# A change to a kernel

A Trainium2 kernel in raw Bass. Each change is traced through the code before it is run; then its result is given, and at the end why.

## The inputs

From the reference program:

~~~python
kernel_name = 'mk_lm_tower_d1_tok_ids512_r4_1aec15'
~~~

The reference program's inputs, by name, type and shape:

~~~text
x: int32 [8, 256]
fside_BSS_pre_trace: float32 [8, 256, 256]
fside_BSS_post_trace: float32 [8, 256, 256]
fside_BSS_attention: float32 [8, 256, 256]
L0_tok_latent_pre_weight: float32 [1, 256, 256]
L0_tok_latent_post_weight: float32 [1, 256, 256]
L0_tok_latent_pre_tau_s: float32 [1, 256, 256]
L0_tok_latent_post_tau_s: float32 [1, 256, 256]
L0_tok_v_w: float32 [128, 256]
L0_tok_v_b: float32 [128]
L0_attn_W_qkvb: float32 [1544, 128]
L0_attn_W_o: float32 [128, 512]
L0_attn_ln_g: float32 [128]
L0_attn_ln_b: float32 [128]
L0_ffn_and_w1: float32 [160, 160]
L0_ffn_and_b1: float32 [160]
L0_ffn_and_w2: float32 [160, 160]
L0_ffn_and_b2: float32 [160]
L0_ffn_or_w1: float32 [160, 160]
L0_ffn_or_b1: float32 [160]
L0_ffn_or_w2: float32 [160, 160]
L0_ffn_or_b2: float32 [160]
L0_ffn_xor_w1: float32 [160, 160]
L0_ffn_xor_b1: float32 [160]
L0_ffn_xor_w2: float32 [160, 160]
L0_ffn_xor_b2: float32 [160]
~~~

## The kernel

This version passes the check below. Parts that the changes do not touch are left out, as marked.

~~~python
from contextlib import ExitStack
import numpy as np
import concourse.bass as bass
from concourse import mybir
F32 = mybir.dt.float32
I32 = mybir.dt.int32
ALU = mybir.AluOpType
ACT = mybir.ActivationFunctionType
AX_X = mybir.AxisListType.X
P = 128
STEPS = 8
NEUR = 256
E = 128
HEADS, DH = 8, 64
NT = STEPS * NEUR // P
NPT = P // STEPS
HALVES = NEUR // P
SB = 2
CH = STEPS // SB
FEAT = 2 * 2 * DH
XW = 2 * DH + 2
QW = 4
NQ = P // 32
COMP = 2 * HEADS * STEPS + 3 * HEADS
OFF_SUM, OFF_BETA = 2 * HEADS * STEPS, 2 * HEADS * STEPS + 2 * HEADS
GE = 160
HID = 3 * GE
GIN = 8
DT = 0.001
EPS = 1e-5
ROUND = 12582912.0
C_ID, C_M16, C_M4, C_CAUS, C_RAMP, C_IOTA, C_STRI = 0, 128, 144, 148, 212, 276, 292
C_ALL = 356
PAIRS = NT // 2
ROWS_AHEAD = 4
GROUPS = NT // 4
BACK_LINKS = 24
def av(t, off, *dims, parts=P, p0=0):
    a = t[:]
    step = a.ap[0][0]
    return bass.AP(a.tensor, a.offset + p0 * step + off, [[step, parts]] + [list(d) for d in dims])
def build(nc, spk_rows, spk_cols, pre, post, att, wpre, wpost, tpre, tpost, vwT, vb, wqkvT, woT, lng, lnb,
          w1, w2, b2, consts, out):
    ctx = ExitStack()
    with ctx:
        def sb(name, shape, dt=F32):
            return ctx.enter_context(nc.sbuf_tensor(name, shape, dt))
        def sem(name):
            return ctx.enter_context(nc.semaphore(name))
        cst = sb("cst", [P, C_ALL])
        X = sb("X", [P, 2, 2 * HEADS * XW])
# ... lines 52 to 60 left out
        F = sb("F", [P, 2, 2 * HEADS * FEAT])
# ... lines 62 to 69 left out
        gam = sb("gam", [P, E])
# ... lines 71 to 74 left out
        hb_tok = sb("hb_tok", [P, NT * E])
# ... lines 76 to 78 left out
        mv = sb("mv", [P, 2, 4, 2])
        veps = sb("veps", [P, 2, 4])
        rstd = sb("rstd", [P, 2, 4])
        mhalf = sb("mhalf", [P, 4])
        xs = sb("xs", [P, 2, P])
        FT = sb("FT", [P, HEADS, 2, 2, P])
# ... lines 85 to 90 left out
        gn = sb("gn", [P, STEPS * HEADS * STEPS])
        an = sb("an", [P, STEPS * HEADS * STEPS])
        inv = sb("inv", [P, STEPS * HEADS * STEPS])
        prod = sb("prod", [P, HEADS * STEPS * STEPS])
        nn = sb("nn", [P, STEPS * HEADS * STEPS])
        den = sb("den", [P, STEPS * HEADS])
        wc = sb("wc", [P, STEPS * HEADS * STEPS])
# ... lines 98 to 101 left out
        vs = F_flat[:, 0:2048].rearrange("p (w u n) -> p w u n", w=2, u=2)
        oT = F_flat[:, 2048:4096].rearrange("p (w u c t) -> p w u c t", w=2, u=2, c=4)
        junk = F_flat[:, 4096:4096 + 12 * GE].rearrange("p (n e) -> p n e", e=GE)
        xa = sb("xa", [P, 2 * E])
        xn = sb("xn", [P, 2 * E])
        h2 = sb("h2", [P, 2, 2 * E])
        z = sb("z", [P, 2, 2 * E])
        fin = sb("fin", [P, 2, 2 * E])
        bits = sb("bits", [P, 2 * 64])
        top = sb("top", [P, 8])
        rem = sb("rem", [P, 8])
        U = sb("U", [P, 2, 2, GIN])
        UT = sb("UT", [GIN, 2, 2, P])
        w1s = sb("w1s", [GIN, 2, HID])
        w2s = sb("w2s", [P, HID])
        b2s = sb("b2s", [P, 3])
        opm = sb("opm", [P, 2, 2, 3])
        nop = sb("nop", [P, 2, 3])
        anyop = sb("anyop", [P, 2])
        act2 = sb("act2", [P, 2, 2])
        y = sb("y", [P, 12])
        res = sb("res", [P, 4])
        hot = sb("hot", [P, 64])
        comp_d = nc.dram_tensor("comp_scratch", (NT * P, COMP), F32, kind="Internal").ap()
        w_d = nc.dram_tensor("w_scratch", (NT * P, HEADS * STEPS), F32, kind="Internal").ap()
        pqk = ctx.enter_context(nc.psum_tensor("pqk", [P, 1024], F32))
        pv = ctx.enter_context(nc.psum_tensor("pv", [P, 512], F32))
        ptr = ctx.enter_context(nc.psum_tensor("ptr", [P, 2, 512], F32))
        pgr = ctx.enter_context(nc.psum_tensor("pgr", [P, 2, 512], F32))
        pms = ctx.enter_context(nc.psum_tensor("pms", [P, 512], F32))
        ident = cst[:, C_ID:C_ID + P]
        pback = [pms, pv]
        phid = [pqk[:], pgr[:].rearrange("p u n -> p (u n)")]
# ... lines 135 to 139 left out
        s_dve = sem("vector_step")
# ... lines 141 to 155 left out
        s_bvar, s_brstd = sem("back_variance"), sem("back_rstd")
        s_u, s_ut, s_uts = sem("mlp_in_ready"), sem("mlp_in_transposed"), sem("mlp_in_evacuated")
        s_hid, s_mlp = sem("hidden_ready"), sem("hidden_used")
        s_res, s_out = sem("result_ready"), [sem("result_stored0"), sem("result_stored1")]
        s_settled = sem("wait_carried")
        block = ctx.enter_context(nc.Block())
        def settled(eng):
            eng.sem_inc(s_settled, 1)
        @block.sync
        def _(sp):
            for credit_of, n in ((s_anew, 2), (s_atr, 2), (s_aev, 2), (s_hev, 2), (s_htr, 2), (s_htok, 2), (s_v, 2),
                                 (s_relu, 1), (s_vev, 1), (s_f, 32), (s_ftr, 16), (s_fev, 2), (s_comp, 2),
                                 (s_cout[0], 16), (s_cout[1], 16), (s_hb, 1), (s_xT, 1),
                                 (s_oT, 3), (s_y, 3), (s_oTs, 2), (s_wexp, 3), (s_xa, 2), (s_hid, 3), (s_ut, 2),
                                 (s_uts, 2), (s_mlp, 2), (s_out[0], 32), (s_out[1], 32)):
                sp.sem_inc(credit_of, n)
            sp.dma_start(lat[:, 2, :], tpre.rearrange("(f p) j -> p f j", p=P)).then_inc(s_tau, 16)
            sp.dma_start(lat[:, 3, :], tpost.rearrange("(f p) j -> p f j", p=P)).then_inc(s_tau, 16)
# ... lines 174 to 183 left out
            def store_blocks(t, u):
                sp.wait_ge(s_comp, t + (1 + 2))
                settled(sp)
                sp.wait_ge(s_vev, t + (1 + 1))
                settled(sp)
                sp.dma_start(comp_d[bass.ds(t * P, P), :], comp[:, u, :]).then_inc(s_cout[u], 16)
            def by_neuron(dram, hf):
                return dram[hf * (NT * P // 2):(hf + 1) * (NT * P // 2), :].rearrange("(p s) c -> p (s c)", s=STEPS)
            for hf in range(HALVES):
# ... lines 193 to 199 left out
                sp.dma_start(cc[:], by_neuron(comp_d, hf)).then_inc(s_cin, 16)
            def store_mix_weights(hf):
                sp.wait_ge(s_wc, hf + 1)
                sp.dma_start(by_neuron(w_d, hf), wc[:]).then_inc(s_wout, 16)
                sp.wait_ge(s_wout, 16 * (hf + 1))
            def load(p, w):
                sp.wait_ge(s_wexp, p * 2 + 1)
                settled(sp)
                sp.wait_ge(s_oT, p * 2 + 1)
                settled(sp)
                for u in range(2):
                    sp.dma_start(wt[:, w, u, :], w_d[bass.ds((p * 2 + u) * P, P), :]).then_inc(s_bload[w], 16)
                    sp.dma_start(vs[:, w, u, :], av(vst, (p * 2 + u) * 512, [1, 512])).then_inc(s_bload[w], 16)
            def store(p, w):
                sp.wait_ge(s_res, p + 1)
                settled(sp)
                for u in range(2):
                    sp.dma_start(out[:, bass.ds((p * 2 + u) * NPT, NPT), :].rearrange("t i e -> i t e"),
                                 fin[:, w, u * E:(u + 1) * E]).then_inc(s_out[w], 16)
            sp.wait_ge(s_f, 32 + 16 * NT)
            sp.wait_ge(s_ftr, 16 + 8 * NT)
            store_mix_weights(0)
            for p in range(3):
                load(p, p % 2)
            for p in range(PAIRS):
                if p + 3 == PAIRS // 2:
                    store_mix_weights(1)
                if p + 3 < PAIRS:
                    load(p + 3, (p + 3) % 2)
                store(p, p % 2)
            for w in range(2):
                sp.wait_ge(s_out[w], 32 + 16 * PAIRS)
        @block.gpsimd
        def _(pool):
            pool.dma_start(spk_i, spk_rows.partition_broadcast(P)).then_inc(s_spk, 16)
            pool.dma_start(col_i[:], spk_cols.rearrange("(f p) b -> p f b", p=P)).then_inc(s_spk, 16)
            pool.dma_start(cst[:], consts).then_inc(s_cst, 16)
            pool.dma_start(vw[:], vwT.rearrange("(c p) e -> p c e", p=P)).then_inc(s_w, 16)
            pool.dma_start(vbias[:], vb).then_inc(s_w, 16)
            pool.dma_start(wqkv[:], wqkvT).then_inc(s_w, 16)
            pool.dma_start(wo[:], woT.rearrange("(c p) e -> p c e", p=P)).then_inc(s_w, 16)
            pool.dma_start(gam[:], lng.partition_broadcast(P)).then_inc(s_w, 16)
            pool.dma_start(bet[:], lnb.partition_broadcast(P)).then_inc(s_w, 16)
            pool.dma_start(w1s[:], w1.rearrange("r k n -> k r n")).then_inc(s_w, 16)
            pool.dma_start(w2s[:], w2.partition_broadcast(P)).then_inc(s_w, 16)
            pool.dma_start(b2s[:], b2.partition_broadcast(P)).then_inc(s_w, 16)
            pool.wait_ge(s_lat, 1)
            with pool.Fori(0, HALVES) as hf:
# ... lines 248 to 266 left out
            with pool.Fori(0, 2) as m:
                g0 = m * 2
                for u in range(2):
                    pool.wait_ge(s_var, g0 + (u + 1))
                    nc.gpsimd.tensor_tensor(rstd[:, u, :], veps[:, u, :], mhalf[:], ALU.pow).then_inc(s_rstd, 1)
                    nc.gpsimd.tensor_tensor(av(hb_tok, (g0 + u) * 512, [E, 4], [1, E]),
                                            h_st[:, u, :].rearrange("p (t e) -> p t e", e=E),
                                            av(bet, 0, [0, 4], [1, E]), ALU.add).then_inc(s_hb, 1)
            def expand(p, w, u):
                if u == 0:
                    pool.wait_ge(s_bload[w], (p - w) * 32 + 64)
                    pool.wait_ge(s_oT, p * 2 + 1)
                nc.gpsimd.tensor_tensor(wexp[:, w, u].rearrange("p h (i t) -> p h i t", t=STEPS),
                                        av(wt, (2 * w + u) * 64, [STEPS, HEADS], [0, NPT], [1, STEPS]),
                                        av(cst, C_M16, [0, HEADS], [1, NPT], [0, STEPS]),
                                        ALU.mult).then_inc(s_wexp, 1)
            def power(p, n):
                pool.wait_ge(s_bvar, p * 2 + (n + 1))
                nc.gpsimd.tensor_tensor(rstd[:, n, 0:2], veps[:, n, 0:2], mhalf[:, 0:2], ALU.pow).then_inc(s_brstd, 1)
            for p in range(2):
                expand(p, p, 0)
# ... lines 288 to 299 left out
        def _(act):
# ... lines 301 to 315 left out
            def evacuate_h(g):
                act.wait_ge(s_hmm, g + 1)
                act.wait_ge(s_htr, g + 1)
                nc.scalar.activation(hT[:, g % 2, :], pgr[:, g % 2, :], ACT.Identity,
                                     bias=vbias[:]).then_inc(s_hev, 1)
            def keep_x(g):
                u = g % 2
                act.wait_ge(s_x, g + 1)
                nc.scalar.activation(av(x_tok, g * 512, [1, 512]), x_st[:, u, :], ACT.Copy)
                act.wait_ge(s_xtr, g + 1)
                nc.scalar.activation(av(xT, g * 512, [1, 512]), pqk[:, u * 512:(u + 1) * 512],
                                     ACT.Copy).then_inc(s_xT, 1)
# ... lines 328 to 332 left out
            def stage(t, u):
                act.wait_ge(s_v, t + 1)
                nc.scalar.activation(xs[:, u, :], av(xT, t * P, [1, P]), ACT.Copy).then_inc(s_xs, 1)
            def evacuate_qkv(t, u):
# ... lines 337 to 352 left out
                yield
            def evacuate_features(t, between=iter(())):
                for h in range(HEADS):
                    act.wait_ge(s_ftr, t * 8 + (16 + h + 1))
                    nc.scalar.activation(FT[:, h].rearrange("p r q t -> p (r q t)"), ptr[:, h % 2, :],
                                         ACT.Copy).then_inc(s_fev, 1)
                    next(between, None)
# ... lines 360 to 371 left out
            def evacuate_out(p, w):
                for u in range(2):
                    act.wait_ge(s_oT, p * 2 + (u + 1 + 3))
                    act.wait_ge(s_y, p * 2 + 1)
                    nc.scalar.activation(oT[:, w, u].rearrange("p c t -> p (c t)"), ptr[:, u, :],
                                         ACT.Copy).then_inc(s_oTs, 1)
            def evacuate_mlp_in(p, w):
                act.wait_ge(s_ut, p + (1 + 2))
                act.wait_ge(s_hid, p * 2 + 1)
                nc.scalar.activation(UT[:, w].rearrange("k u t -> k (u t)"), pback[w][0:GIN, 2 * P:4 * P],
                                     ACT.Copy).then_inc(s_uts, 1)
            evacuate_out(0, 0)
            with act.Fori(0, PAIRS // 2 - 1) as m:
# ... lines 385 to 390 left out
        @block.vector
        def _(dve):
            count = [0, 0]
            def link(ins):
                ins.then_inc(s_dve, 1)
                count[1] += 1
                dve.wait_ge(s_dve, count[0] + count[1])
            nc.vector.memset(mhalf[:], -0.5)
            nc.vector.memset(U[:], 1.0)
            dve.wait_ge(s_spk, 32)
# ... lines 401 to 405 left out
            link(nc.vector.tensor_scalar(lat[:, 0:2, :], lat[:, 0:2, :], DT, None, ALU.mult))
            nc.vector.memset(rstd[:], 0.0).then_inc(s_lat, 1)
            before = count[1]
            with dve.Fori(0, HALVES) as hf:
                for k in range(CH):
# ... lines 411 to 414 left out
                    dve.wait_ge(s_pre, c + 1)
                    def halves(out_, in0, col, in1, in0_fixed=None, op=ALU.add):
                        for b in range(SB):
                            js = slice(b * NEUR, (b + 1) * NEUR)
                            last = nc.vector.scalar_tensor_tensor(
                                out_[:, js], in0_fixed if in0_fixed is not None else in0[:, js],
                                av(col, hf * STEPS + SB * k + b, [1, 1]), in1[:, js], ALU.mult, op)
                        return last
# ... lines 423 to 434 left out
            def h_statistics(g):
                u = g % 2
                dve.wait_ge(s_htr, g + (1 + 2))
                dve.wait_ge(s_hb, max(g, 1))
                nc.vector.tensor_copy(h_st[:, u, :], ptr[:, u, :])
                for t in range(4):
# ... lines 441 to 445 left out
                link(last)
                nc.vector.tensor_scalar(veps[:, u, :], mv[:, u, :, 1], EPS, None, ALU.add).then_inc(s_var, 1)
            def h_normalise(g):
                u = g % 2
                dve.wait_ge(s_rstd, g + 1)
                dve.wait_ge(s_xT, max(g, 1))
                for t in range(4):
                    last = nc.vector.tensor_scalar(x_st[:, u, t * E:(t + 1) * E], h_st[:, u, t * E:(t + 1) * E],
                                                   mv[:, u, t, 0:1], rstd[:, u, t:t + 1], ALU.subtract, ALU.mult)
                last.then_inc(s_x, 1)
# ... lines 456 to 460 left out
            def features(t, u):
                dve.wait_ge(s_relu, t + (1 + 1))
                dve.wait_ge(s_ftr, t * 8 + 8)
                dve.wait_ge(s_cout[u], (t - u) * 8 + 16)
                for j in range(2 * HEADS):
                    base = u * 2 * HEADS * XW + j * XW
                    nc.vector.scalar_tensor_tensor(
                        F[:, u, j * FEAT:(j + 1) * FEAT].rearrange("p (r d) -> p r d", r=2),
                        av(X, base + 2, [0, 2], [1, 2 * DH]), 1.0, av(X, base, [1, 2], [1, 2 * DH]),
                        ALU.mult, ALU.mult,
                        accum_out=comp[:, u, OFF_SUM + j:OFF_SUM + j + 1]).then_inc(s_f, 1)
            def blocks(t, u):
                dve.wait_ge(s_comp, t + 2)
                dve.wait_ge(s_gram, t + 1)
                link(nc.vector.tensor_tensor(gmask[:].rearrange("p (j i t) -> p j i t", i=QW, t=STEPS),
                                             pgr[:, u, :].rearrange("p (j i t) -> p j i t", i=QW, t=STEPS),
                                             av(cst, C_M4, [0, 2 * HEADS], [1, QW], [0, STEPS]), ALU.mult))
                nc.vector.tensor_reduce(comp[:, u, 0:OFF_SUM].rearrange("p (j t) -> p j t", t=STEPS),
                                        av(gmask, 0, [32, 2 * HEADS], [1, STEPS], [STEPS, QW]), AX_X,
                                        ALU.add).then_inc(s_comp, 1)
            T3 = STEPS * HEADS
            def solve_setup(hf):
                if hf:
                    dve.wait_ge(s_wc, hf)
                nc.vector.memset(nn[:], 0.0)
                link(nc.vector.memset(inv[:], 0.0))
                nc.vector.memset(av(inv, 0, [65, STEPS], [8, HEADS]), 1.0)
                dve.wait_ge(s_cin, hf * 16 + 16)
                ccv = cc[:].rearrange("p (s c) -> p s c", c=COMP)
                nc.vector.reciprocal(rsum[:], ccv[:, :, OFF_SUM:OFF_BETA])
                link(nc.vector.tensor_scalar(beta[:], ccv[:, :, OFF_BETA:COMP], 1.0, None, ALU.add))
                rk = av(rsum, 0, [0, STEPS], [2, HEADS], [2 * HEADS, STEPS])
                gv = gn[:].rearrange("p (t h s) -> p t h s", t=STEPS, h=HEADS)
                an_v = an[:].rearrange("p (t h s) -> p t h s", t=STEPS, h=HEADS)
                nc.vector.reciprocal(beta[:], beta[:])
                nc.vector.tensor_tensor(gv, av(cc, 0, [1, STEPS], [16, HEADS], [COMP, STEPS]), rk, ALU.mult)
                link(nc.vector.tensor_tensor(an_v, av(cc, 8, [1, STEPS], [16, HEADS], [COMP, STEPS]), rk, ALU.mult))
                nc.vector.tensor_tensor(bk[:], beta[:], av(rsum, 0, [2 * HEADS, STEPS], [2, HEADS]),
                                        ALU.mult).then_inc(s_cused, 1)
                link(nc.vector.tensor_tensor(an_v, an_v, av(rsum, 1, [2 * HEADS, STEPS], [2, HEADS], [0, STEPS]),
                                             ALU.mult))
                nc.vector.tensor_tensor(gv, gv, av(bk, 0, [HEADS, STEPS], [1, HEADS], [0, STEPS]), ALU.mult)
                link(nc.vector.tensor_tensor(an_v, an_v, av(cst, C_CAUS, [STEPS, STEPS], [0, HEADS], [1, STEPS]),
                                             ALU.mult))
                link(nc.vector.tensor_tensor(gv, gv, av(cst, C_STRI, [STEPS, STEPS], [0, HEADS], [1, STEPS]),
                                             ALU.mult))
                nc.vector.memset(av(gn, 0, [65, STEPS], [8, HEADS]), -1.0)
                link(nc.vector.tensor_reduce(den[:], an[:].rearrange("p (a s) -> p a s", s=STEPS), AX_X, ALU.add))
                link(nc.vector.tensor_scalar(den[:], den[:], EPS, None, ALU.add))
                link(nc.vector.reciprocal(den[:], den[:]))
                link(nc.vector.tensor_scalar(den[:], den[:], float(DH) ** -0.5, None, ALU.mult))
            def row(dst, coef, t, n, negate):
                pr_ = av(prod, 0, [n * n, HEADS], [n, n], [1, n])
                link(nc.vector.tensor_tensor(pr_, av(inv, 0, [8, HEADS], [1, n], [T3, n]),
                                             av(coef, t * T3, [8, HEADS], [0, n], [1, n]), ALU.mult))
                link(nc.vector.tensor_reduce(av(dst, t * T3, [8, HEADS], [1, n]), pr_, AX_X, ALU.add,
                                             negate=negate))
            def solve_rows(t, n):
                row(inv, gn, t, n, True)
                row(nn, an, t, n, False)
            def solve_end(hf):
                if hf:
                    dve.wait_ge(s_wout, 16 * hf)
                link(nc.vector.tensor_tensor(nn[:].rearrange("p (a u) -> p a u", u=STEPS),
                                             nn[:].rearrange("p (a u) -> p a u", u=STEPS),
                                             av(den, 0, [1, STEPS * HEADS], [0, STEPS]), ALU.mult))
                nc.vector.tensor_tensor(wc[:].rearrange("p (u h t) -> p u h t", u=STEPS, h=HEADS),
                                        av(nn, 0, [1, STEPS], [8, HEADS], [T3, STEPS]),
                                        av(beta, 0, [HEADS, STEPS], [1, HEADS], [0, STEPS]),
                                        ALU.mult).then_inc(s_wc, 1)
            def looped(passes, links):
                assert count[1] - before == links, count[1] - before
                count[:] = [0, before + passes * links]
            HT = NT // 2
# ... lines 535 to 545 left out
            solve_setup(0)
            before = count[1]
            with dve.Fori(0, HT // 2 - 1) as m:
                count[0] = m * 10
                for u in range(2):
                    features(m * 2 + (HT + 2 + u), u)
                    blocks(m * 2 + (HT + 1 + u), 1 - u)
                    solve_rows(m * 2 + u, STEPS)
            looped(HT // 2 - 1, 10)
            blocks(NT - 1, 1)
            for t in range(STEPS - 2, STEPS):
                solve_rows(t, t + 1)
            solve_end(0)
            def w2v(t):
                return t.rearrange("p (u e) -> p u e", u=2)
            def stats(src, n):
                for u in range(2):
                    last = nc.vector.bn_stats(stat[:, u, :], src[:, u * E:(u + 1) * E])
                link(last)
                settled(dve)
                for u in range(2):
                    last = nc.vector.bn_aggr(mv[:, n, u, :], stat[:, u, :])
                link(last)
                nc.vector.tensor_scalar(veps[:, n, 0:2], mv[:, n, 0:2, 1], EPS, None, ALU.add).then_inc(s_bvar, 1)
            def normalise(src, dst, p, n):
                dve.wait_ge(s_brstd, p * 2 + (n + 1))
                for u in range(2):
                    last = nc.vector.tensor_scalar(dst[:, u * E:(u + 1) * E], src[:, u * E:(u + 1) * E],
                                                   mv[:, n, u, 0:1], rstd[:, n, u:u + 1], ALU.subtract, ALU.mult)
                link(last)
            def residual(p, w):
                dve.wait_ge(s_y, p * 2 + (2 + 3))
                nc.vector.tensor_tensor(xa[:], av(x_tok, p * 2 * E, [1, 2 * E]), pback[w][:, 0:2 * E],
                                        ALU.add).then_inc(s_xa, 1)
                dve.wait_ge(s_xa, p + (1 + 2))
                stats(xa, 0)
            def second_norm(p, w):
                normalise(xa, xn, p, 0)
                link(nc.vector.tensor_tensor(w2v(xn[:]), w2v(xn[:]), av(gam, 0, [0, 2], [1, E]), ALU.mult))
                link(nc.vector.tensor_tensor(h2[:, w], xn[:], av(hb_tok, p * 2 * E, [1, 2 * E]), ALU.add))
                stats(h2[:, w], 1)
            def mlp_inputs(p, w):
                normalise(h2[:, w], z[:, w], p, 1)
                zw = w * 2 * E
                link(nc.vector.scalar_tensor_tensor(w2v(bits[:]), av(z, zw + 16, [E, 2], [1, 64]), 0.5,
                                                    av(cst, C_RAMP, [0, 2], [1, 64]), ALU.is_gt, ALU.mult))
                link(nc.vector.tensor_reduce(top[:], bits[:].rearrange("p (n b) -> p n b", b=16), AX_X, ALU.max))
                link(nc.vector.tensor_scalar(rem[:], top[:], -1.0, 16.0, ALU.mult, ALU.add))
                dve.wait_ge(s_ut, p + 1)
                nc.vector.scalar_tensor_tensor(U[:, w, :, 0:4], top[:].rearrange("p (u n) -> p u n", u=2), 0.0,
                                               rem[:].rearrange("p (u n) -> p u n", u=2), ALU.is_gt, ALU.mult)
                nc.vector.tensor_copy(U[:, w, :, 4:7], av(z, zw + 1, [E, 2], [1, 3])).then_inc(s_u, 1)
                om = opm[:, w]
                link(nc.vector.tensor_scalar(om, av(z, zw + 1, [E, 2], [1, 3]), 0.5, None, ALU.is_gt))
                nc.vector.tensor_reduce(anyop[:], om, AX_X, ALU.max)
                link(nc.vector.tensor_scalar(nop[:], om, -1.0, 1.0, ALU.mult, ALU.add))
                nc.vector.tensor_tensor(om[:, :, 1], om[:, :, 1], nop[:, :, 0], ALU.mult)
                nc.vector.tensor_tensor(om[:, :, 2], nop[:, :, 0], nop[:, :, 1], ALU.mult)
                link(nc.vector.tensor_scalar(act2[:, w], av(z, zw, [E, 2]), 0.5, 2.0, ALU.is_ge, ALU.mult))
                link(nc.vector.tensor_tensor(act2[:, w], act2[:, w], anyop[:], ALU.mult))
            def second_layer(p, u):
                dve.wait_ge(s_hid, p * 2 + (u + 1 + 3))
                for r in range(2):
                    for op in range(3):
                        last = nc.vector.scalar_tensor_tensor(
                            junk[:, u * 6 + r * 3 + op, :], phid[u][:, r * 512 + op * GE:r * 512 + (op + 1) * GE], 0.0,
                            w2s[:, op * GE:(op + 1) * GE], ALU.max, ALU.mult,
                            accum_out=y[:, u * 6 + r * 3 + op:u * 6 + r * 3 + op + 1])
                last.then_inc(s_mlp, 1)
            def finish(p, w):
                zw = w * 2 * E
                dve.wait_ge(s_mlp, p * 2 + (2 + 2))
                link(nc.vector.tensor_tensor(y[:].rearrange("p (a o) -> p a o", o=3),
                                             y[:].rearrange("p (a o) -> p a o", o=3),
                                             av(b2s, 0, [0, 4], [1, 3]), ALU.add))
                link(nc.vector.tensor_tensor(y[:].rearrange("p (u r o) -> p u r o", r=2, o=3),
                                             y[:].rearrange("p (u r o) -> p u r o", r=2, o=3),
                                             av(opm, w * 6, [3, 2], [0, 2], [1, 3]), ALU.mult))
                link(nc.vector.tensor_reduce(res[:], y[:].rearrange("p (a o) -> p a o", o=3), AX_X, ALU.add))
                link(nc.vector.tensor_scalar(res[:], res[:], -1.0, 16.0, ALU.max, ALU.min))
                link(nc.vector.tensor_scalar(res[:], res[:], ROUND, ROUND, ALU.add, ALU.subtract))
                link(nc.vector.tensor_scalar(res[:], res[:], 0.0, 15.0, ALU.max, ALU.min))
                link(nc.vector.tensor_tensor(hot[:].rearrange("p (a k) -> p a k", k=16),
                                             av(cst, C_IOTA, [0, 4], [1, 16]), av(res, 0, [1, 4], [0, 16]),
                                             ALU.is_equal))
                link(nc.vector.tensor_tensor(w2v(hot[:]), w2v(hot[:]), av(act2, w * 2, [1, 2], [0, 32]), ALU.mult))
                zo = av(z, zw + 80, [E, 2], [1, 32])
                link(nc.vector.tensor_tensor(zo, zo, w2v(hot[:]), ALU.add))
                dve.wait_ge(s_out[w], (p - w) * 16 + 32)
                nc.vector.tensor_tensor(fin[:, w], h2[:, w], z[:, w], ALU.add).then_inc(s_res, 1)
            def back_and_finish(p, w):
                residual(p, w)
                second_layer(p - 1, 0)
                second_norm(p, w)
                second_layer(p - 1, 1)
                mlp_inputs(p, w)
                finish(p - 1, 1 - w)
            solve_setup(1)
            rows = iter(range(STEPS))
            for n in range(ROWS_AHEAD):
                t = next(rows)
                solve_rows(t, t + 1)
            residual(0, 0)
            second_norm(0, 0)
            mlp_inputs(0, 0)
            for p in range(1, 3):
                for n in range((STEPS - ROWS_AHEAD) // 2):
                    t = next(rows)
                    solve_rows(t, t + 1)
                if p == 2:
                    solve_end(1)
                back_and_finish(p, p % 2)
            before = count[1]
            with dve.Fori(0, PAIRS // 2 - 2) as m:
                count[0] = m * (2 * BACK_LINKS)
                for w in range(2):
                    back_and_finish(m * 2 + (w + 3), 1 - w)
            looped(PAIRS // 2 - 2, 2 * BACK_LINKS)
            back_and_finish(PAIRS - 1, 1)
            for u in range(2):
                second_layer(PAIRS - 1, u)
            finish(PAIRS - 1, 1)
        @block.tensor
        def _(pe):
            mm, tr = nc.tensor.matmul, nc.tensor.transpose
# ... lines 671 to 681 left out
            def h_product(g):
                pe.wait_ge(s_hev, g + 1)
                for c in range(2):
                    last = mm(pgr[:, g % 2, :], vw[:, c, :], av(attT, g * 512 + c * NEUR * STEPS, [1, 512]),
                              start=(c == 0), stop=(c == 1))
                last.then_inc(s_hmm, 1)
            def h_transpose(g):
                pe.wait_ge(s_hev, g + (1 + 2))
                pe.wait_ge(s_htok, g + 1)
                for t in range(4):
                    last = tr(ptr[:, g % 2, t * P:(t + 1) * P], hT[:, g % 2, t * P:(t + 1) * P], ident)
                last.then_inc(s_htr, 1)
            def x_transpose(g):
                u = g % 2
                pe.wait_ge(s_x, g + 1)
                pe.wait_ge(s_xT, max(g, 1))
                for t in range(4):
                    last = tr(pqk[:, u * 512 + t * P:u * 512 + (t + 1) * P], x_st[:, u, t * P:(t + 1) * P], ident)
                last.then_inc(s_xtr, 1)
# ... lines 701 to 708 left out
            def project(t, u):
# ... lines 710 to 716 left out
                mm(pv[:], xs[:, u, :], wqkv[:, 1024:1536], start=True, stop=True)
                mm(pms[:, 0:HEADS], xs[:, u, :], wqkv[:, 1536:1544], start=True, stop=True).then_inc(s_v, 1)
            def gram(t, u, h):
                pe.wait_ge(s_fev, t * 8 + (h + 1 + 2))
# ... lines 721 to 728 left out
            def transpose_head(t, u, h):
# ... lines 730 to 735 left out
                last.then_inc(s_ftr, 1)
            def front(t, u, first=False, last=False):
                transpose_head(t, u, 0)
                if not last:
                    project(t + 1, 1 - u)
                if not first:
                    gram(t - 1, 1 - u, HEADS - 1)
                for h in range(1, HEADS):
                    transpose_head(t, u, h)
                    gram(t, u, h - 1)
# ... lines 746 to 752 left out
            def mix_values(p, w):
# ... lines 754 to 761 left out
                pe.wait_ge(s_xa, p + 1)
                pe.wait_ge(s_uts, p + 1)
                for u in range(2):
                    pe.wait_ge(s_oTs, p * 2 + (u + 1 + 2))
# ... lines 766 to 769 left out
            def first_layer(p, w):
                pe.wait_ge(s_u, p + 1)
                for u in range(2):
                    last = mm(pback[w][0:GIN, (2 + u) * P:(3 + u) * P], U[:, w, u, :], ident, start=True, stop=True)
                last.then_inc(s_ut, 1)
                pe.wait_ge(s_uts, p + (1 + 2))
                for u in range(2):
                    pe.wait_ge(s_mlp, p * 2 + (u + 1))
                    for r in range(2):
                        last = mm(phid[u][:, r * 512:r * 512 + HID], UT[:, w, u, :], w1s[:, r, :], start=True, stop=True)
                    last.then_inc(s_hid, 1)
            mix_values(0, 0)
            with pe.Fori(0, PAIRS // 2 - 1) as m:
# ... lines 783 to 788 left out
def constants():
# ... lines 790 to 797 left out
    c[:, C_RAMP:C_RAMP + 64] = np.tile(16 - np.arange(16), 4)
    c[:, C_IOTA:C_IOTA + 16] = np.arange(16)
    return c
def kernel(**inputs):
# ... lines 802 to 827 left out
    args = [nc.dram_tensor(k, v.shape, mybir.dt.from_np(v.dtype), kind="ExternalInput").ap()
            for k, v in arrays.items()]
    out = nc.dram_tensor("out", (STEPS, NEUR, E), F32, kind="ExternalOutput").ap()
# ... lines 831 to 833 left out
~~~

## The check

Each version is built for the chip and then run in the instruction-level simulator with its race detector on. The run must end, and the outputs must be finite and agree with the reference within bounds. A version can fail by a data race, a semaphore race, a deadlock, NaN or inf, wrong values, a read of memory that it has not written, or a refusal by the build. The simulator fills memory that was never written with NaN and refuses most reads of bytes that still belong to an earlier tile. The race detector takes semaphore waits and drains, with what follows from them, as order. Queue order serves between TensorE's matmuls and transposes, except in the row-tile case below; on another engine it does not order a compute instruction's write after an earlier compute instruction's read, whatever the distance. It also counts as data races, when nothing orders them, two engines on one PSUM bank and 32-partition quadrant, reads included; two matmuls from different row tiles of one tiling mode into one bank and quadrant; and two Pool instructions in which different Q7 cores both read or both write the same 16 partitions, the cores being counted from each operand's start partition. A wait on an engine's compute instruction covers its earlier compute instructions. Most reads of SBUF or PSUM bytes last written under another tensor's name are refused, padding included.

## Change 1, to the kernel above

~~~diff
--- before.py
+++ after.py
@@ -34,7 +34,7 @@
 PAIRS = NT // 2
 ROWS_AHEAD = 4
 GROUPS = NT // 4
-BACK_LINKS = 24
+TWO_PAIRS = 31
 def av(t, off, *dims, parts=P, p0=0):
     a = t[:]
     step = a.ap[0][0]
@@ -91,7 +91,7 @@
         gn = sb("gn", [P, STEPS * HEADS * STEPS])
         an = sb("an", [P, STEPS * HEADS * STEPS])
         inv = sb("inv", [P, STEPS * HEADS * STEPS])
-        prod = sb("prod", [P, HEADS * STEPS * STEPS])
+        prod = sb("prod", [P, 2, HEADS * STEPS * STEPS])
         nn = sb("nn", [P, STEPS * HEADS * STEPS])
         den = sb("den", [P, STEPS * HEADS])
         wc = sb("wc", [P, STEPS * HEADS * STEPS])
@@ -102,11 +102,11 @@
         vs = F_flat[:, 0:2048].rearrange("p (w u n) -> p w u n", w=2, u=2)
         oT = F_flat[:, 2048:4096].rearrange("p (w u c t) -> p w u c t", w=2, u=2, c=4)
         junk = F_flat[:, 4096:4096 + 12 * GE].rearrange("p (n e) -> p n e", e=GE)
+        FT_flat = FT[:].rearrange("p h r q t -> p (h r q t)")
+        z_all = FT_flat[:, 0:NT * E]
+        h2_all = FT_flat[:, NT * E:2 * NT * E]
         xa = sb("xa", [P, 2 * E])
         xn = sb("xn", [P, 2 * E])
-        h2 = sb("h2", [P, 2, 2 * E])
-        z = sb("z", [P, 2, 2 * E])
-        fin = sb("fin", [P, 2, 2 * E])
         bits = sb("bits", [P, 2 * 64])
         top = sb("top", [P, 8])
         rem = sb("rem", [P, 8])
@@ -115,13 +115,13 @@
         w1s = sb("w1s", [GIN, 2, HID])
         w2s = sb("w2s", [P, HID])
         b2s = sb("b2s", [P, 3])
-        opm = sb("opm", [P, 2, 2, 3])
-        nop = sb("nop", [P, 2, 3])
-        anyop = sb("anyop", [P, 2])
-        act2 = sb("act2", [P, 2, 2])
-        y = sb("y", [P, 12])
-        res = sb("res", [P, 4])
-        hot = sb("hot", [P, 64])
+        opm = sb("opm", [P, 4, 3])
+        nop = sb("nop", [P, 4, 3])
+        anyop = sb("anyop", [P, 4])
+        act2 = sb("act2", [P, 4])
+        y = sb("y", [P, 4, 2, 3])
+        res = sb("res", [P, 8])
+        hot = sb("hot", [P, 8 * 16])
         comp_d = nc.dram_tensor("comp_scratch", (NT * P, COMP), F32, kind="Internal").ap()
         w_d = nc.dram_tensor("w_scratch", (NT * P, HEADS * STEPS), F32, kind="Internal").ap()
         pqk = ctx.enter_context(nc.psum_tensor("pqk", [P, 1024], F32))
@@ -156,7 +156,7 @@
         s_bvar, s_brstd = sem("back_variance"), sem("back_rstd")
         s_u, s_ut, s_uts = sem("mlp_in_ready"), sem("mlp_in_transposed"), sem("mlp_in_evacuated")
         s_hid, s_mlp = sem("hidden_ready"), sem("hidden_used")
-        s_res, s_out = sem("result_ready"), [sem("result_stored0"), sem("result_stored1")]
+        s_res, s_out = sem("result_ready"), sem("result_stored")
         s_settled = sem("wait_carried")
         block = ctx.enter_context(nc.Block())
         def settled(eng):
@@ -167,7 +167,7 @@
                                  (s_relu, 1), (s_vev, 1), (s_f, 32), (s_ftr, 16), (s_fev, 2), (s_comp, 2),
                                  (s_cout[0], 16), (s_cout[1], 16), (s_hb, 1), (s_xT, 1),
                                  (s_oT, 3), (s_y, 3), (s_oTs, 2), (s_wexp, 3), (s_xa, 2), (s_hid, 3), (s_ut, 2),
-                                 (s_uts, 2), (s_mlp, 2), (s_out[0], 32), (s_out[1], 32)):
+                                 (s_uts, 2), (s_mlp, 2)):
                 sp.sem_inc(credit_of, n)
             sp.dma_start(lat[:, 2, :], tpre.rearrange("(f p) j -> p f j", p=P)).then_inc(s_tau, 16)
             sp.dma_start(lat[:, 3, :], tpost.rearrange("(f p) j -> p f j", p=P)).then_inc(s_tau, 16)
@@ -210,25 +210,23 @@
                 for u in range(2):
                     sp.dma_start(wt[:, w, u, :], w_d[bass.ds((p * 2 + u) * P, P), :]).then_inc(s_bload[w], 16)
                     sp.dma_start(vs[:, w, u, :], av(vst, (p * 2 + u) * 512, [1, 512])).then_inc(s_bload[w], 16)
-            def store(p, w):
-                sp.wait_ge(s_res, p + 1)
-                settled(sp)
-                for u in range(2):
-                    sp.dma_start(out[:, bass.ds((p * 2 + u) * NPT, NPT), :].rearrange("t i e -> i t e"),
-                                 fin[:, w, u * E:(u + 1) * E]).then_inc(s_out[w], 16)
+            def store(b):
+                sp.wait_ge(s_res, b + 1)
+                for t in range(4 * b, 4 * b + 4):
+                    sp.dma_start(out[:, t * NPT:(t + 1) * NPT, :].rearrange("t i e -> i t e"),
+                                 z_all[:, t * E:(t + 1) * E]).then_inc(s_out, 16)
             sp.wait_ge(s_f, 32 + 16 * NT)
             sp.wait_ge(s_ftr, 16 + 8 * NT)
             store_mix_weights(0)
-            for p in range(3):
+            for p in range(PAIRS):
+                if p == PAIRS // 2:
+                    store_mix_weights(1)
                 load(p, p % 2)
-            for p in range(PAIRS):
-                if p + 3 == PAIRS // 2:
-                    store_mix_weights(1)
-                if p + 3 < PAIRS:
-                    load(p + 3, (p + 3) % 2)
-                store(p, p % 2)
-            for w in range(2):
-                sp.wait_ge(s_out[w], 32 + 16 * PAIRS)
+                if p % 2 and p > 4:
+                    store((p - 5) // 2)
+            for b in range((PAIRS - 4) // 2, PAIRS // 2):
+                store(b)
+            sp.wait_ge(s_out, 16 * NT)
         @block.gpsimd
         def _(pool):
             pool.dma_start(spk_i, spk_rows.partition_broadcast(P)).then_inc(s_spk, 16)
@@ -391,10 +389,14 @@
         @block.vector
         def _(dve):
             count = [0, 0]
-            def link(ins):
+            def step(ins):
                 ins.then_inc(s_dve, 1)
                 count[1] += 1
-                dve.wait_ge(s_dve, count[0] + count[1])
+                return count[0] + count[1]
+            def link(ins, meanwhile=iter(())):
+                done = step(ins)
+                next(meanwhile, None)
+                dve.wait_ge(s_dve, done)
             nc.vector.memset(mhalf[:], -0.5)
             nc.vector.memset(U[:], 1.0)
             dve.wait_ge(s_spk, 32)
@@ -509,18 +511,26 @@
                 link(nc.vector.tensor_scalar(den[:], den[:], EPS, None, ALU.add))
                 link(nc.vector.reciprocal(den[:], den[:]))
                 link(nc.vector.tensor_scalar(den[:], den[:], float(DH) ** -0.5, None, ALU.mult))
-            def row(dst, coef, t, n, negate):
-                pr_ = av(prod, 0, [n * n, HEADS], [n, n], [1, n])
-                link(nc.vector.tensor_tensor(pr_, av(inv, 0, [8, HEADS], [1, n], [T3, n]),
-                                             av(coef, t * T3, [8, HEADS], [0, n], [1, n]), ALU.mult))
-                link(nc.vector.tensor_reduce(av(dst, t * T3, [8, HEADS], [1, n]), pr_, AX_X, ALU.add,
-                                             negate=negate))
+            def products(b, coef, t, n):
+                return nc.vector.tensor_tensor(av(prod, b * 512, [n * n, HEADS], [n, n], [1, n]),
+                                               av(inv, 0, [8, HEADS], [1, n], [T3, n]),
+                                               av(coef, t * T3, [8, HEADS], [0, n], [1, n]), ALU.mult)
+            def row(dst, b, t, n, negate):
+                return nc.vector.tensor_reduce(av(dst, t * T3, [8, HEADS], [1, n]),
+                                               av(prod, b * 512, [n * n, HEADS], [n, n], [1, n]), AX_X, ALU.add,
+                                               negate=negate)
             def solve_rows(t, n):
-                row(inv, gn, t, n, True)
-                row(nn, an, t, n, False)
+                inv_prod = step(products(0, gn, t, n))
+                mix_prod = step(products(1, an, t - 1, n))
+                dve.wait_ge(s_dve, inv_prod)
+                step(row(inv, 0, t, n, True))
+                dve.wait_ge(s_dve, mix_prod)
+                link(row(nn, 1, t - 1, n, False))
             def solve_end(hf):
                 if hf:
                     dve.wait_ge(s_wout, 16 * hf)
+                link(products(1, an, STEPS - 1, STEPS))
+                link(row(nn, 1, STEPS - 1, STEPS, False))
                 link(nc.vector.tensor_tensor(nn[:].rearrange("p (a u) -> p a u", u=STEPS),
                                              nn[:].rearrange("p (a u) -> p a u", u=STEPS),
                                              av(den, 0, [1, STEPS * HEADS], [0, STEPS]), ALU.mult))
@@ -550,121 +560,129 @@
                 for u in range(2):
                     features(m * 2 + (HT + 2 + u), u)
                     blocks(m * 2 + (HT + 1 + u), 1 - u)
-                    solve_rows(m * 2 + u, STEPS)
+                    solve_rows(m * 2 + (u + 1), STEPS)
             looped(HT // 2 - 1, 10)
             blocks(NT - 1, 1)
-            for t in range(STEPS - 2, STEPS):
-                solve_rows(t, t + 1)
+            solve_rows(STEPS - 1, STEPS)
             solve_end(0)
             def w2v(t):
                 return t.rearrange("p (u e) -> p u e", u=2)
-            def stats(src, n):
+            def stats(src, n, meanwhile=iter(())):
                 for u in range(2):
                     last = nc.vector.bn_stats(stat[:, u, :], src[:, u * E:(u + 1) * E])
-                link(last)
+                link(last, meanwhile)
                 settled(dve)
                 for u in range(2):
                     last = nc.vector.bn_aggr(mv[:, n, u, :], stat[:, u, :])
                 link(last)
                 nc.vector.tensor_scalar(veps[:, n, 0:2], mv[:, n, 0:2, 1], EPS, None, ALU.add).then_inc(s_bvar, 1)
-            def normalise(src, dst, p, n):
-                dve.wait_ge(s_brstd, p * 2 + (n + 1))
-                for u in range(2):
-                    last = nc.vector.tensor_scalar(dst[:, u * E:(u + 1) * E], src[:, u * E:(u + 1) * E],
-                                                   mv[:, n, u, 0:1], rstd[:, n, u:u + 1], ALU.subtract, ALU.mult)
-                link(last)
-            def residual(p, w):
+            def second_layer(p):
+                dve.wait_ge(s_mlp, p * 2 + 2)
+                for u in range(2):
+                    dve.wait_ge(s_hid, p * 2 + (u + 1 + 3))
+                    for r in range(2):
+                        for op in range(3):
+                            last = nc.vector.scalar_tensor_tensor(
+                                junk[:, u * 6 + r * 3 + op, :], phid[u][:, r * 512 + op * GE:r * 512 + (op + 1) * GE],
+                                0.0, w2s[:, op * GE:(op + 1) * GE], ALU.max, ALU.mult,
+                                accum_out=y[:, y_pair[0] * 2 + u, r, op:op + 1])
+                            if r * 3 + op == 5:
+                                last.then_inc(s_mlp, 1)
+                            yield
+            def some(steps, n):
+                for _ in range(n):
+                    next(steps, None)
+            def two_norms(p, w, mlp):
                 dve.wait_ge(s_y, p * 2 + (2 + 3))
                 nc.vector.tensor_tensor(xa[:], av(x_tok, p * 2 * E, [1, 2 * E]), pback[w][:, 0:2 * E],
                                         ALU.add).then_inc(s_xa, 1)
                 dve.wait_ge(s_xa, p + (1 + 2))
                 stats(xa, 0)
-            def second_norm(p, w):
-                normalise(xa, xn, p, 0)
-                link(nc.vector.tensor_tensor(w2v(xn[:]), w2v(xn[:]), av(gam, 0, [0, 2], [1, E]), ALU.mult))
-                link(nc.vector.tensor_tensor(h2[:, w], xn[:], av(hb_tok, p * 2 * E, [1, 2 * E]), ALU.add))
-                stats(h2[:, w], 1)
-            def mlp_inputs(p, w):
-                normalise(h2[:, w], z[:, w], p, 1)
-                zw = w * 2 * E
-                link(nc.vector.scalar_tensor_tensor(w2v(bits[:]), av(z, zw + 16, [E, 2], [1, 64]), 0.5,
-                                                    av(cst, C_RAMP, [0, 2], [1, 64]), ALU.is_gt, ALU.mult))
-                link(nc.vector.tensor_reduce(top[:], bits[:].rearrange("p (n b) -> p n b", b=16), AX_X, ALU.max))
-                link(nc.vector.tensor_scalar(rem[:], top[:], -1.0, 16.0, ALU.mult, ALU.add))
+                for u in range(2):
+                    last = nc.vector.scalar_tensor_tensor(xn[:, u * E:(u + 1) * E], xa[:, u * E:(u + 1) * E],
+                                                          mv[:, 0, u, 0:1], gam[:], ALU.subtract, ALU.mult)
+                scaled = step(last)
+                some(mlp, 3)
+                dve.wait_ge(s_dve, scaled)
+                dve.wait_ge(s_brstd, p * 2 + 1)
+                for u in range(2):
+                    last = nc.vector.scalar_tensor_tensor(av(h2_all, p * 2 * E + u * E, [1, E]),
+                                                          xn[:, u * E:(u + 1) * E], rstd[:, 0, u:u + 1],
+                                                          av(hb_tok, p * 2 * E + u * E, [1, E]), ALU.mult, ALU.add)
+                link(last, mlp)
+                stats(av(h2_all, p * 2 * E, [1, 2 * E]), 1, mlp)
+                some(mlp, 4)
+                dve.wait_ge(s_brstd, p * 2 + 2)
+                for u in range(2):
+                    last = nc.vector.tensor_scalar(av(z_all, p * 2 * E + u * E, [1, E]),
+                                                   av(h2_all, p * 2 * E + u * E, [1, E]), mv[:, 1, u, 0:1],
+                                                   rstd[:, 1, u:u + 1], ALU.subtract, ALU.mult)
+                link(last, mlp)
+                link(nc.vector.scalar_tensor_tensor(w2v(bits[:]), av(z_all, p * 2 * E + 16, [E, 2], [1, 64]), 0.5,
+                                                    av(cst, C_RAMP, [0, 2], [1, 64]), ALU.is_gt, ALU.mult), mlp)
+                link(nc.vector.tensor_reduce(top[:], bits[:].rearrange("p (n b) -> p n b", b=16), AX_X, ALU.max), mlp)
+                rest = step(nc.vector.tensor_scalar(rem[:], top[:], -1.0, 16.0, ALU.mult, ALU.add))
                 dve.wait_ge(s_ut, p + 1)
+                nc.vector.tensor_copy(U[:, w, :, 4:7], av(z_all, p * 2 * E + 1, [E, 2], [1, 3]))
+                dve.wait_ge(s_dve, rest)
                 nc.vector.scalar_tensor_tensor(U[:, w, :, 0:4], top[:].rearrange("p (u n) -> p u n", u=2), 0.0,
-                                               rem[:].rearrange("p (u n) -> p u n", u=2), ALU.is_gt, ALU.mult)
-                nc.vector.tensor_copy(U[:, w, :, 4:7], av(z, zw + 1, [E, 2], [1, 3])).then_inc(s_u, 1)
-                om = opm[:, w]
-                link(nc.vector.tensor_scalar(om, av(z, zw + 1, [E, 2], [1, 3]), 0.5, None, ALU.is_gt))
-                nc.vector.tensor_reduce(anyop[:], om, AX_X, ALU.max)
-                link(nc.vector.tensor_scalar(nop[:], om, -1.0, 1.0, ALU.mult, ALU.add))
-                nc.vector.tensor_tensor(om[:, :, 1], om[:, :, 1], nop[:, :, 0], ALU.mult)
-                nc.vector.tensor_tensor(om[:, :, 2], nop[:, :, 0], nop[:, :, 1], ALU.mult)
-                link(nc.vector.tensor_scalar(act2[:, w], av(z, zw, [E, 2]), 0.5, 2.0, ALU.is_ge, ALU.mult))
-                link(nc.vector.tensor_tensor(act2[:, w], act2[:, w], anyop[:], ALU.mult))
-            def second_layer(p, u):
-                dve.wait_ge(s_hid, p * 2 + (u + 1 + 3))
-                for r in range(2):
-                    for op in range(3):
-                        last = nc.vector.scalar_tensor_tensor(
-                            junk[:, u * 6 + r * 3 + op, :], phid[u][:, r * 512 + op * GE:r * 512 + (op + 1) * GE], 0.0,
-                            w2s[:, op * GE:(op + 1) * GE], ALU.max, ALU.mult,
-                            accum_out=y[:, u * 6 + r * 3 + op:u * 6 + r * 3 + op + 1])
-                last.then_inc(s_mlp, 1)
-            def finish(p, w):
-                zw = w * 2 * E
-                dve.wait_ge(s_mlp, p * 2 + (2 + 2))
-                link(nc.vector.tensor_tensor(y[:].rearrange("p (a o) -> p a o", o=3),
-                                             y[:].rearrange("p (a o) -> p a o", o=3),
-                                             av(b2s, 0, [0, 4], [1, 3]), ALU.add))
-                link(nc.vector.tensor_tensor(y[:].rearrange("p (u r o) -> p u r o", r=2, o=3),
-                                             y[:].rearrange("p (u r o) -> p u r o", r=2, o=3),
-                                             av(opm, w * 6, [3, 2], [0, 2], [1, 3]), ALU.mult))
-                link(nc.vector.tensor_reduce(res[:], y[:].rearrange("p (a o) -> p a o", o=3), AX_X, ALU.add))
+                                               rem[:].rearrange("p (u n) -> p u n", u=2), ALU.is_gt,
+                                               ALU.mult).then_inc(s_u, 1)
+                for _ in mlp:
+                    pass
+            def finish(b):
+                zb = b * 4 * E
+                link(nc.vector.tensor_scalar(opm[:], av(z_all, zb + 1, [E, 4], [1, 3]), 0.5, None, ALU.is_gt))
+                nc.vector.tensor_reduce(anyop[:], opm[:], AX_X, ALU.max)
+                nc.vector.tensor_scalar(act2[:], av(z_all, zb, [E, 4]), 0.5, 2.0, ALU.is_ge, ALU.mult)
+                link(nc.vector.tensor_scalar(nop[:], opm[:], -1.0, 1.0, ALU.mult, ALU.add))
+                dve.wait_ge(s_mlp, b * 4 + (4 + 2))
+                nc.vector.tensor_tensor(y[:].rearrange("p v r o -> p (v r) o"), y[:].rearrange("p v r o -> p (v r) o"),
+                                        av(b2s, 0, [0, 8], [1, 3]), ALU.add)
+                nc.vector.tensor_tensor(opm[:, :, 1], opm[:, :, 1], nop[:, :, 0], ALU.mult)
+                nc.vector.tensor_tensor(opm[:, :, 2], nop[:, :, 0], nop[:, :, 1], ALU.mult)
+                link(nc.vector.tensor_tensor(act2[:], act2[:], anyop[:], ALU.mult))
+                link(nc.vector.tensor_tensor(y[:], y[:], av(opm, 0, [3, 4], [0, 2], [1, 3]), ALU.mult))
+                link(nc.vector.tensor_reduce(res[:], y[:].rearrange("p v r o -> p (v r) o"), AX_X, ALU.add))
                 link(nc.vector.tensor_scalar(res[:], res[:], -1.0, 16.0, ALU.max, ALU.min))
                 link(nc.vector.tensor_scalar(res[:], res[:], ROUND, ROUND, ALU.add, ALU.subtract))
                 link(nc.vector.tensor_scalar(res[:], res[:], 0.0, 15.0, ALU.max, ALU.min))
                 link(nc.vector.tensor_tensor(hot[:].rearrange("p (a k) -> p a k", k=16),
-                                             av(cst, C_IOTA, [0, 4], [1, 16]), av(res, 0, [1, 4], [0, 16]),
+                                             av(cst, C_IOTA, [0, 8], [1, 16]), av(res, 0, [1, 8], [0, 16]),
                                              ALU.is_equal))
-                link(nc.vector.tensor_tensor(w2v(hot[:]), w2v(hot[:]), av(act2, w * 2, [1, 2], [0, 32]), ALU.mult))
-                zo = av(z, zw + 80, [E, 2], [1, 32])
-                link(nc.vector.tensor_tensor(zo, zo, w2v(hot[:]), ALU.add))
-                dve.wait_ge(s_out[w], (p - w) * 16 + 32)
-                nc.vector.tensor_tensor(fin[:, w], h2[:, w], z[:, w], ALU.add).then_inc(s_res, 1)
-            def back_and_finish(p, w):
-                residual(p, w)
-                second_layer(p - 1, 0)
-                second_norm(p, w)
-                second_layer(p - 1, 1)
-                mlp_inputs(p, w)
-                finish(p - 1, 1 - w)
+                hv = hot[:].rearrange("p (v k) -> p v k", k=32)
+                link(nc.vector.tensor_tensor(hv, hv, av(act2, 0, [1, 4], [0, 32]), ALU.mult))
+                zo = av(z_all, zb + 80, [E, 4], [1, 32])
+                link(nc.vector.tensor_tensor(zo, zo, hv, ALU.add))
+                nc.vector.tensor_tensor(av(z_all, zb, [1, 4 * E]), av(h2_all, zb, [1, 4 * E]),
+                                        av(z_all, zb, [1, 4 * E]), ALU.add).then_inc(s_res, 1)
+            y_pair = [0]
+            def back(p, w):
+                y_pair[0] = 1 - w
+                two_norms(p, w, second_layer(p - 1))
             solve_setup(1)
-            rows = iter(range(STEPS))
-            for n in range(ROWS_AHEAD):
-                t = next(rows)
+            for t in range(1, ROWS_AHEAD):
                 solve_rows(t, t + 1)
-            residual(0, 0)
-            second_norm(0, 0)
-            mlp_inputs(0, 0)
-            for p in range(1, 3):
-                for n in range((STEPS - ROWS_AHEAD) // 2):
-                    t = next(rows)
-                    solve_rows(t, t + 1)
-                if p == 2:
-                    solve_end(1)
-                back_and_finish(p, p % 2)
+            two_norms(0, 0, iter(()))
+            for t in range(ROWS_AHEAD, STEPS):
+                solve_rows(t, t + 1)
+                if t == (STEPS + ROWS_AHEAD) // 2:
+                    back(1, 1)
+            solve_end(1)
+            back(2, 0)
+            finish(0)
             before = count[1]
             with dve.Fori(0, PAIRS // 2 - 2) as m:
-                count[0] = m * (2 * BACK_LINKS)
-                for w in range(2):
-                    back_and_finish(m * 2 + (w + 3), 1 - w)
-            looped(PAIRS // 2 - 2, 2 * BACK_LINKS)
-            back_and_finish(PAIRS - 1, 1)
-            for u in range(2):
-                second_layer(PAIRS - 1, u)
-            finish(PAIRS - 1, 1)
+                count[0] = m * TWO_PAIRS
+                back(m * 2 + 3, 1)
+                back(m * 2 + 4, 0)
+                finish(m + 1)
+            looped(PAIRS // 2 - 2, TWO_PAIRS)
+            back(PAIRS - 1, 1)
+            y_pair[0] = 1
+            for _ in second_layer(PAIRS - 1):
+                pass
+            finish(PAIRS // 2 - 1)
         @block.tensor
         def _(pe):
             mm, tr = nc.tensor.matmul, nc.tensor.transpose
~~~

### Trace

1. The hunks in order.
- `BACK_LINKS = 24` becomes `TWO_PAIRS = 31`.
- `prod` grows to two halves of 512 floats.
- `z_all` and `h2_all` become views of `FT`; `h2`, `z`, `fin` go.
- `opm`, `nop`, `anyop`, `act2`, `y`, `res`, `hot` widen to two pairs.
- `s_out` becomes one semaphore, and its credits go.
- The sync queue: `store(b)` covers four tiles, and the stores' place among the loads changes.
- `link` splits into `step` and a wait, with optional work between.
- `row` splits into `products` and `row`; `solve_rows` does inverse row t and mix row t-1; `solve_end` adds the last mix row.
- The front loop passes t = m*2+u+1 with n = 8.
- The back half becomes `two_norms`, a generator `second_layer`, and `finish(b)` once per two pairs.

2. `FT` holds 8*2*2*128 = 4096 floats per partition. NT = 16, so `z_all` is 0:2048 and `h2_all` 2048:4096; both fit. Does anything still use `FT` when the first `h2_all` write comes? `blocks(NT - 1, 1)` has `dve.wait_ge(s_gram, t + 1)`, that is 16, before `two_norms(0, 0)`. The gram products read FT after ScalarE's copies (`pe.wait_ge(s_fev, ...)`). The printed part of `gram` does not show the increment of `s_gram`; as `blocks` already takes it to cover the Gram result, FT's readers precede it. The views carry the name of FT, so no foreign-name read arises. This closes.

3. Link counts. One `two_norms`: 2 (stats) + 1 (`scaled`) + 1 (h2) + 2 (stats) + 1 (z) + 1 (bits) + 1 (top) + 1 (`rest`) = 10. `finish`: opm, nop, act2, y, res, three clamps/rounds, hot, hv, zo = 11. Two pairs plus one finish is 31, matching `TWO_PAIRS`. The front loop: `blocks` 1, `solve_rows` 4, twice, is 10, matching `looped(HT // 2 - 1, 10)`. The asserts hold.

4. Sync queue. `store(0)` follows load(5). load(5) needs `s_oT` 11, which is 3 credits and 8 tiles, pairs 0 to 3. `finish(0)` follows back(2) and needs no load beyond those already issued. At p = 4, `store_mix_weights(1)` needs `solve_end(1)`, which follows back(1). `solve_end(1)` waits for `s_wout` 16, given by the first store. At p = 7, `store(1)` needs backs 3 and 4, already loaded. The tail stores 2 and 3. The final wait is 16*16 for sixteen DMAs. No cycle appears in the printed lines.

5. `solve_rows` values, t = 1, n = 8. `products(0, gn, 1, 8)` gives row 1 of the inverse; row 0 stays the identity row set by the setup memset. `products(1, an, 0, 8)` uses `an` row 0, with entries beyond the diagonal zeroed by the causal mask (the constant's construction is left out). Not-yet-final inverse rows are finite identity rows, so they add zero. The last trip of the loop has m = 2, u = 1, t = 6; then t = 7, and `solve_end` does mix row 7. Values would be right in queue order.

6. Ordering in `solve_rows`. The instructions are:
- `inv_prod = step(products(0, gn, t, n))`, reading inv rows 0..n-1;
- `mix_prod = step(products(1, an, t - 1, n))`, also reading inv through `av(inv, 0, [8, HEADS], [1, n], [T3, n])`;
- `dve.wait_ge(s_dve, inv_prod)`;
- `step(row(inv, 0, t, n, True))`, writing `av(inv, t * 64, [8, HEADS], [1, n])`.

Does the write touch what the second product reads? At t = 1, n = 8 the read covers inv offsets s*64 + 8h + j for all s below 8, so floats 0..511; the write covers 64..127. At the tail call t = 7, n = 8 it writes 448..511, also read. In the second half, n = t+1: at t = 1, n = 2 the read takes s = 0 and 1, j = 0 and 1, and the write takes s = 1, j = 0 and 1. The overlap exists in every call.

7. Does any wait order that read before that write? With c increments beforehand, `inv_prod` is c+1 and `mix_prod` c+2. The only wait between the second product and the write is for c+1, which the first product alone meets. `dve.wait_ge(s_dve, mix_prod)` stands after the write. A wait on a compute instruction covers that engine's compute instructions before it, not the later one. The check states that queue order outside TensorE does not order a compute instruction's write after an earlier compute instruction's read, whatever the distance. The multiplier of zero in `an` makes the value harmless, but the bytes are still accessed. So the inv read by `mix_prod` and the inv write by `row` are unordered: a write-after-read race, on the first `solve_rows` of the loop at t = 1.

8. The other halves of `prod`. The inverse reduction reads half 0 after `inv_prod`; the mix reduction reads half 1 after `mix_prod`. The closing `link` covers both reductions before the next call. These close.

9. The back half, briefly. `scaled` is waited for before h2 reads `xn`. `rest` is waited for before `rem` is read. `finish(b)` waits `s_mlp` at 4b+6, which is 2 credits plus 4(b+1), all of pairs 2b and 2b+1. The reads of `opm` by the `anyop` reduction precede the linked `nop`, so the later in-place masks are ordered. `y` is reduced under a link before the next pair rewrites it. `U` columns 4:7 and 0:4 are disjoint, and both follow the wait on `s_ut`. New operands are fp32, with at most one PSUM tensor each.

10. Weighing. Counts, aliasing and queue order hold. The fault of step 7 is met on every schedule, since no wait in the text orders the pair, and it comes before any of the back half. The values would probably stay right. The forecast is a data race on `inv` between the mix product and the inverse-row reduction.

Verdict before the run: it fails with a data race (chance of passing: 6 in 100).

### Result

The version failed with a data race.

~~~text
RaceCondition: Single-core race (core 0)
WRITE(inv) without proper synchronization with prior op READ(inv) which is DVE instruction #352, but this WRITE is only synchronized with DVE instructions through #351.
Prior Instruction I-1414 : DVE TensorTensor out=[dt.float32@prod_set+512:[[1024, 128], [1, 512]]] in=[dt.float32@inv_set:[[512, 128], [1, 64], [64, 8]], dt.float32@an_set:R[DVE_tmp_1419][[512, 128], [8, 8], [0, 8], [1, 8]]] op=AluOpType.mult  update:S[vector_step]++1
Current Instruction I-1424 : DVE TensorReduce out=[dt.float32@inv_set:R[DVE_tmp_1425][[512, 128], [1, 64]]] in=[dt.float32@prod_set:[[1024, 128], [8, 64], [1, 8]]] op=AluOpType.add axis=AxisListType.X negate=True  update:S[vector_step]++1
~~~

## Trying a fix

Step 7 already found this fault. The prior READ(inv), DVE instruction #352, is the product into prod at +512, counted as `mix_prod`; the current WRITE(inv) is the inverse row's TensorReduce, synchronized only through #351, the product counted as `inv_prod`.

~~~diff
--- before.py
+++ after.py
@@ -521,9 +521,8 @@
                                                negate=negate)
             def solve_rows(t, n):
-                inv_prod = step(products(0, gn, t, n))
+                step(products(0, gn, t, n))
                 mix_prod = step(products(1, an, t - 1, n))
-                dve.wait_ge(s_dve, inv_prod)
+                dve.wait_ge(s_dve, mix_prod)
                 step(row(inv, 0, t, n, True))
-                dve.wait_ge(s_dve, mix_prod)
                 link(row(nn, 1, t - 1, n, False))
             def solve_end(hf):
~~~

The count `mix_prod` includes both products, so one wait orders both reads of `inv` before its row is written, and both halves of `prod` before they are reduced. The products stay paired, as do the reductions, and the closing `link` covers the latter. Four increments remain, so the count of 10 holds. The rewritten back half has not yet been run, and a second fault there, or in the unprinted lines, is the main risk. Chance of passing: 84 in 100.

The patched version passed the check.

The pass confirms that waiting for `mix_prod` before the write of `inv` ends the reported race, and that the unchanged counts of 10 and 31 hold; the patched version was not run on a chip. The patch cures the fault for the check. It gives up one overlap: the inverse row's reduction can no longer start before the mix product is done.

## Why change 1 failed

The deciding rule is the check's: outside TensorE, queue order does not order a compute instruction's write after an earlier compute instruction's read. Before the change, `row` linked each product and each reduction, so every read of `inv` was awaited before the next write.

On the chip's side, the Trainium skill's PSUM page calls the VectorE queue strict FIFO. Row t also meets an `an` coefficient that the causal mask likely makes zero, its values being left out.

On a chip. Only the checker objects to this; by the code and the pages no harm to the result on a chip follows (not run).

The trace in hindsight. The forecast was right, by the real cause. Steps 6 and 7 decided it. Step 1 is false in one detail: `opm` and `act2` keep their 12 and 4 floats per partition and are only reshaped, while the other five widen. Step 5's "add zero" holds for the mix product, but in the inverse product row t itself meets the -1 diagonal of `gn` and supplies the 1 on its diagonal. Recounted: 10 links per `two_norms`, 11 per `finish`, 31 per two pairs, and 10 per front trip all hold. Step 7's placing of the race at t = 1 is consistent, but the message gives a register address, not the trip. Step 2 rested on the left-out part of `gram`. Step 5's values, and step 7's remark that the value is harmless, rested on the left-out mask constants; the race in step 7 does not rest on them. The patched version's pass agrees with step 3 on the 31 and the 10, both of which it keeps, and with step 4 on the sync queue.

To carry over. When a wait before a write is moved or dropped, check that waits or drains still order the write after every earlier read of the bytes it overwrites, not just after the producer of the write's own input. In this check, between compute instructions, queue order serves for that only on TensorE, except between two matmuls from different row tiles of one tiling mode into one bank and quadrant.
